# A change to a kernel

A Trainium2 kernel in raw Bass. Each change is traced through the code before it is run; then its result is given, and at the end why.

## The inputs

From the reference program:

~~~python
kernel_name = 'mk_seq_preln_d2_jaxref_r8_26b24a'
~~~

The reference program's inputs, by name, type and shape:

~~~text
L0_attn_x: float32 [2, 1024, 128]
L0_attn_ln_scale: float32 [128]
L0_attn_ln_bias: float32 [128]
L0_attn_Wq: float32 [128, 1024]
L0_attn_Wkv: float32 [128, 512]
L0_attn_qn_scale: float32 [64]
L0_attn_qn_bias: float32 [64]
L0_attn_kn_scale: float32 [64]
L0_attn_kn_bias: float32 [64]
L0_attn_Wout: float32 [1024, 128]
L0_ffn_W1: float32 [8, 128, 512]
L0_ffn_b1: float32 [8, 512]
L0_ffn_W2: float32 [8, 512, 128]
L0_ffn_b2: float32 [8, 128]
L0_ffn_Wr: float32 [128, 8]
L0_ffn_br: float32 [8]
L0_ffn_gamma: float32 [128]
L0_ffn_beta: float32 [128]
L1_attn_key_in: float32 [256, 4, 128]
L1_attn_value_in: float32 [256, 4, 128]
L1_attn_ln_g: float32 [128]
L1_attn_ln_b: float32 [128]
L1_attn_Wu: float32 [256, 128]
L1_attn_bu: float32 [256]
L1_attn_Wv: float32 [256, 128]
L1_attn_bv: float32 [256]
L1_attn_Wb: float32 [128, 128]
L1_attn_bb: float32 [128]
L1_attn_qqw: float32 [128]
L1_attn_qqb: float32 [128]
L1_attn_qkw: float32 [128]
L1_attn_qkb: float32 [128]
L1_attn_lqw: float32 [128]
L1_attn_lqb: float32 [128]
L1_attn_lkw: float32 [128]
L1_attn_lkb: float32 [128]
L1_attn_Wo: float32 [128, 256]
L1_attn_bo: float32 [128]
L1_attn_w_rel: float32 [127]
L1_ffn_w_gate: int32 [384, 128]
L1_ffn_w_up: int32 [384, 128]
L1_ffn_w_down: int32 [128, 384]
~~~

## The kernel

This version passes the check below. Parts that the changes do not touch are left out, as marked.

~~~python
from contextlib import ExitStack
import numpy as np
import concourse.bass as bass
from concourse import mybir
F32 = mybir.dt.float32
F32R = mybir.dt.float32r
I32 = mybir.dt.int32
U32 = mybir.dt.uint32
ALU = mybir.AluOpType
ACT = mybir.ActivationFunctionType
AX_X = mybir.AxisListType.X
P = 128
BATCH, SEQ, DIM = 2, 1024, 128
TILES = SEQ // P
HEADS, GROUPS, DH = 16, 4, 64
INNER, KV = HEADS * DH, GROUPS * DH
# ... lines 17 to 20 left out
EH, S = 256, 128
UVB = 2 * EH + S
CHUNK = 64
# ... lines 24 to 26 left out
LN_EPS, ATT_EPS = 1e-5, 1e-6
# ... lines 28 to 31 left out
SLOTS = GROUPS * SEQ // QB
LAG = 5
ADDED = 5
ADDS = ADDED + 1
K_AT, V_AT, Q_AT, U_AT = 0, KV, 2 * KV, 2 * KV + INNER
PROJ = U_AT + INNER
LOG_EXP = 6
T = 4
# ... lines 40 to 42 left out
LNS = 4 * CHUNKS
W_UVB, W_O, W_GATE, W_UP, W_DOWN, W_TILES = 0, 5, 7, 10, 13, 16
# ... lines 45 to 50 left out
def over_last(t, n):
    return t.unsqueeze(2).broadcast_to([t.shape[0], t.shape[1], n])
# ... lines 53 to 58 left out
        def sem(name):
            return ctx.enter_context(nc.semaphore(name))
# ... lines 61 to 80 left out
def first_layer(nc, a, xv, x, ident, wt, psum, sb, sem, c):
    with ExitStack() as own:
        def mine(name, shape, dt=F32):
            return sb(name, shape, dt, own)
        wproj = mine("wproj", [P, PROJ])
# ... lines 86 to 90 left out
        firsts = mine("firsts", [P, 2, HEADS])
        aln_s = mine("aln_s", [P, 1])
        aln_b = mine("aln_b", [P, 1])
# ... lines 94 to 100 stand in the diff
        eps = mine("eps", [P, 1])
        xnt = mine("xnt", [P, BATCH, SEQ])
# ... lines 103 to 106 left out
        vb = mine("vb", [P, GROUPS, TILES, DH])
# ... lines 108 to 119 left out
        ksq = [spare(0)[:, i * 2 * KV:(i + 1) * 2 * KV] for i in range(2)]
        kn = [spare(1 + i).rearrange("p (h t d) -> p h t d", t=2, d=DH) for i in range(2)]
        qsq = spare(7)
        u_kept_at = [spare(3 + i).rearrange("p (h d) -> p h d", d=DH) for i in range(2)]
        qn = [spare(5 + i) for i in range(2)]
        folding = spare(6).rearrange("p (h d) -> p h d", d=DH)
        xn = [(spare(7), xnt[:, 1, :])[b].rearrange("p (j d) -> p j d", d=DIM) for b in range(BATCH)]
# ... lines 127 to 129 left out
        x_in = [sem(f"x_in{b}") for b in range(BATCH)]
# ... lines 131 to 139 left out
        w_float = sem("w_float")
        w_turned = sem("w_turned")
        w_kept = sem("w_kept")
        dve_step = sem("dve_step")
        pool_step = sem("pool_step")
# ... lines 145 to 150 stand in the diff
        wk_centred = sem("wk_centred")
        wq_centred = sem("wq_centred")
        cross_made = sem("cross_made")
        scaled_made = sem("scaled_made")
        firsts_made = sem("firsts_made")
# ... lines 156 to 158 left out
        ksq_made = sem("ksq_made")
        v_made = sem("v_made")
# ... lines 161 to 163 left out
        kn_made = sem("kn_made")
        k_turned = sem("k_turned")
        kh_made = sem("kh_made")
        kl_made = sem("kl_made")
        q_projected = sem("q_projected")
        u_projected = sem("u_projected")
        qsq_made = sem("qsq_made")
        qsum_made = sem("qsum_made")
# ... lines 172 to 179 stand in the diff
        scored = sem("scored")
        part_made = sem("part_made")
# ... lines 182 to 195 left out
        x_added = sem("x_added")
# ... lines 197 to 203 left out
        biases = [a["L1_attn_bu"][0:P], a["L1_attn_bu"][P:EH], a["L1_attn_bv"][0:P], a["L1_attn_bv"][P:EH], a["L1_attn_bb"]]
        small += [(c["uvb_bias"][:, e:e + 1], column(v)) for e, v in enumerate(biases)]
# ... lines 206 to 216 stand in the diff
        key_scores = [[banks(2 + 2 * u + h, 1) for h in range(2)] for u in range(2)]
        outp = banks(6, 1)
        sums = banks(7, 1)
# ... lines 220 to 228 left out
        def _(sp):
            for h in range(2):
                sp.dma_start(x[:, 0, h * T:(h + 1) * T], xv[0][:, h * T:(h + 1) * T]).then_inc(x_in[0], 16)
            sp.dma_start(wproj[:, K_AT:K_AT + KV], a["L0_attn_Wkv"][:, 0:KV]).then_inc(wkv_in, 16)
            sp.dma_start(wproj[:, V_AT:V_AT + KV], a["L0_attn_Wkv"][:, KV:2 * KV]).then_inc(wkv_in, 16)
            sp.dma_start(wproj[:, Q_AT:Q_AT + INNER], a["L0_attn_Wq"]).then_inc(wq_in, 16)
# ... lines 235 to 257 left out
        def _(pool):
            steps = [0]
            def link(ins):
                steps[0] += 1
                ins.then_inc(pool_step, 1)
                pool.wait_ge(pool_step, steps[0])
            pool.memset(eps[:, :], ATT_EPS).then_inc(marks_made, 1)
# ... lines 265 to 269 left out
            pool.wait_ge(ident_made, 1)
            pool.wait_ge(marks_made, 3)
# ... lines 272 to 296 stand in the diff
                    pool.wait_ge(rate_step, done + rates[0])
                pool.wait_ge(qsum_made, n + 1)
                follow(pool.tensor_scalar(q[:, 3, :], q[:, 0, :], -0.5 / DH, -0.5 * ATT_EPS, ALU.mult, ALU.add))
                pool.wait_ge(q_guess, n + 1)
                follow(pool.tensor_tensor(q[:, 3, :], q[:, 3, :], q[:, 2, :], ALU.mult))
# ... lines 302 to 321 stand in the diff
                    for u in range(1, ADDED + 1):
# ... lines 323 to 330 left out
                    if m < SLOTS - 1:
                        pool.wait_ge(pool_added, ADDS * n + ADDED)
                        pool.wait_ge(tail_made, 2 * (n + 1 - b))
                        pool.tensor_tensor(to, to, tail, ALU.add).then_inc(pool_added, 1)
        @block.tensor
        def _(pe):
            def turn_x(b, first, end):
                for j in range(first, end):
                    last = pe.transpose(banks(0, 2)[:, j * P:(j + 1) * P], xn[b][:, j, :], ident[:, :])
                last.then_inc(xn_turned, 1)
            def turn_w(first, end):
                for t in range(first, end):
                    last = pe.transpose(banks(0, 2)[:, (t - first) * P:(t - first + 1) * P], raw[:, t * P:(t + 1) * P], ident[:, :])
                last.then_inc(w_turned, 1)
            def project(b, j, to, first):
                return pe.matmul(to, xnt[:, b, j * P:(j + 1) * P], wproj[:, first:first + to.shape[1]], start=True, stop=True)
            def keys_values(b, s):
# ... lines 348 to 363 stand in the diff
                elif b:
                    pe.wait_ge(part_made, 8 * SLOTS * b)
                else:
                    pe.wait_ge(xnt_made, 2)
# ... lines 368 to 372 left out
            def norms(b, j):
                n = TILES * b + j
# ... lines 375 to 382 stand in the diff
                    last = project(b, j, qc_at[:, k * 512:(k + 1) * 512], Q_AT + k * 512)
                last.then_inc(q_projected, 1)
# ... lines 385 to 396 stand in the diff
                    last = project(b, j, u_at[:, k * 512:(k + 1) * 512], U_AT + k * 512)
# ... lines 398 to 410 stand in the diff
            def unit_scores(n, k):
# ... lines 412 to 414 left out
                t, hp = divmod(pair, PAIRS)
# ... lines 416 to 422 stand in the diff
                    pe.wait_ge(part_made, 8 * n + k)
# ... lines 424 to 428 left out
            def tile_scores(n, kt):
# ... lines 430 to 432 left out
                    pe.wait_ge(max_placed[n % 2], 16 * 8 * (n // 2 + 1))
# ... lines 434 to 440 stand in the diff
                for k, (key, query) in enumerate(((kh, qh), (kh, ql), (kl, qh))):
# ... lines 442 to 458 left out
            def add_up(n):
                if n:
                    pe.wait_ge(x_added, n)
# ... lines 462 to 482 left out
            def attention(b, end):
                for ph in range(LAG, end):
                    m, k = divmod(ph, 4)
# ... lines 486 to 492 stand in the diff
                    if m < SLOTS:
                        unit_scores(SLOTS * b + m, 2 * k + 1)
                    m, k = divmod(ph - LAG - 1, 4)
# ... lines 496 to 498 left out
                    m, k = divmod(ph - LAG - 5, 4)
                    if 0 <= m < SLOTS and k == 0:
# ... lines 501 to 535 stand in the diff
            turn_x(0, 0, T)
            pe.wait_ge(xn_made[0], 2)
            turn_x(0, T, TILES)
            pe.wait_ge(wk_centred, 1)
            pe.wait_ge(wkv_in, 32)
# ... lines 541 to 553 stand in the diff
            turn_keys(1, 0)
            keys_values(1, 2)
            turn_keys(1, 1)
# ... lines 557 to 563 stand in the diff
        def _(act):
# ... lines 565 to 569 left out
            def keep_x(b, first, end):
                act.activation(xnt[:, b, first * P:end * P], banks(0, 2)[:, first * P:end * P], ACT.Identity,
                               bias=aln_b[:, 0:1], scale=aln_s[:, 0:1]).then_inc(xnt_made, 1)
            def square_keys(b, s):
                n = STEPS * b + s
# ... lines 575 to 584 stand in the diff
                act.wait_ge(ksum_made, n + 1)
                act.activation(r[:, 1, :], r[:, 0, :], ACT.Ln, bias=eps[:, 0:1], scale=1.0 / DH).then_inc(k_log, 1)
                act.wait_ge(k_log, n + 1)
                act.activation(r[:, 2, :], r[:, 1, :], ACT.Exp, scale=-0.5).then_inc(k_guess, 1)
            def high_keys(b, s):
                n = STEPS * b + s
                act.wait_ge(k_turned, n + 1)
                act.activation(kh[:, :, s * QB:(s + 1) * QB], k_turn_at.rearrange("p (g q) -> p g q", g=GROUPS), ACT.Copy).then_inc(kh_made, 1)
            def square_queries(b, j):
                n = TILES * b + j
                act.wait_ge(q_projected, n + 1)
                if j:
                    act.wait_ge(qsum_made, n)
                act.activation(qsq, qc_at, ACT.Square).then_inc(qsq_made, 1)
# ... lines 599 to 606 stand in the diff
                r = q_rate[:, j % 2]
                act.wait_ge(qsum_made, n + 1)
                act.activation(r[:, 1, :], r[:, 0, :], ACT.Ln, bias=eps[:, 0:1], scale=1.0 / DH).then_inc(q_log, 1)
                act.wait_ge(q_log, n + 1)
                act.activation(r[:, 2, :], r[:, 1, :], ACT.Exp, scale=-0.5).then_inc(q_guess, 1)
            def high_queries(b, j):
                n = TILES * b + j
                act.wait_ge(q_turned, n + 1)
                if n == 0:
                    act.wait_ge(shift_made, 1)
                act.activation(qh[:, :, j * P:(j + 1) * P], q_turn_at.rearrange("p (h q) -> p h q", q=P), ACT.Identity, bias=q_bias[:, 0:1])\
                    .then_inc(qh_made, 1)
            def keep_w(first, end):
                act.activation(wt[:, first * P:end * P], banks(0, 2), ACT.Copy).then_inc(w_kept, 1)
            def exps(n, kt):
                b, m = divmod(n, SLOTS)
                if m:
                    act.wait_ge(pv_made, TILES * (n - 1) + kt + 1)
                    if kt <= ADDED:
                        act.wait_ge(pool_added, ADDS * (n - 1) + max(kt, 1))
                    else:
                        act.wait_ge(tail_made, 2 * (n - b))
                for h in range(2):
                    act.wait_ge(key_scored, 2 * (TILES * n + kt) + h + 1)
                    act.activation(pt[kt][:, h, :], key_scores[kt % 2][h], ACT.Exp).then_inc(exp_made, 1)
            def keep_out(n):
# ... lines 633 to 635 left out
                act.activation(ot, outp, ACT.Copy).then_inc(out_kept, 1)
            def invert(n):
# ... lines 638 to 640 left out
                act.activation(rinv, sums, ACT.Ln).then_inc(log_made, 1)
# ... lines 642 to 666 stand in the diff
                    m, k = divmod(ph - LAG - 5, 4)
                    if 0 <= m < SLOTS and k == 0:
# ... lines 669 to 690 stand in the diff
            act.wait_ge(pool_added, ADDS * (SLOTS - 1) + 1)
            square_keys(1, 0)
# ... lines 693 to 702 left out
            guess_keys(1, 2)
            high_keys(1, 1)
            square_keys(1, 3)
# ... lines 706 to 712 stand in the diff
        def _(dve):
            steps = [0]
            def link(ins):
                steps[0] += 1
                ins.then_inc(dve_step, 1)
                dve.wait_ge(dve_step, steps[0])
            def moments(b, first, end):
                for j in range(first, end):
                    last = dve.bn_stats(stats[:, j, :], x[:, b, j, :])
                link(last)
                for j in range(first, end):
                    last = dve.bn_aggr(mv[:, j, :], stats[:, j, :])
                link(last)
            def variances(b):
# ... lines 727 to 733 stand in the diff
                mean = wmean[:, 0:heads]
                link(dve.tensor_reduce(mean, w, AX_X, ALU.add))
                link(dve.tensor_scalar(mean, mean, 1.0 / DH, None, ALU.mult))
                dve.tensor_tensor(w, w, over_last(mean, DH), ALU.subtract).then_inc(made, 1)
# ... lines 738 to 743 left out
            def shifts():
                dve.wait_ge(cross_made, 1)
                for h in range(2):
                    dve.tensor_scalar(shift[:, h, 1:], cross[:, 1, 1:], cross[:, 1, 0:1], None, ALU.subtract)
                    last = dve.tensor_reduce(shift[:, h, 0:1], cross[:, 3, :], AX_X, ALU.add)
                link(last)
# ... lines 750 to 767 stand in the diff
                dve.wait_ge(ksq_made, n + 1)
                if s >= 2:
                    dve.wait_ge(kn_made, n - 1)
                dve.tensor_reduce(k_rate[:, s % 2, 0, :], ksq[s % 2].rearrange("p (h d) -> p h d", d=DH), AX_X, ALU.add).then_inc(ksum_made, 1)
# ... lines 772 to 783 stand in the diff
                at = slice(s * QB, (s + 1) * QB)
                dve.tensor_tensor(kl[:, :, at], k_turn_at.rearrange("p (g q) -> p g q", g=GROUPS), kh[:, :, at].bitcast(F32), ALU.subtract)\
                   .then_inc(kl_made, 1)
# ... lines 787 to 804 stand in the diff
                at = slice(j * P, (j + 1) * P)
                dve.scalar_tensor_tensor(out=ql[:, :, at], in0=q_turn_at.rearrange("p (h q) -> p h q", q=P), scalar=q_bias[:, 0:1],
                                         in1=qh[:, :, at].bitcast(F32), op0=ALU.add, op1=ALU.subtract).then_inc(ql_made, 1)
            def largest(n, k):
                pair, half = divmod(k, 2)
                to = part[:, pair % 2, :, :]
# ... lines 811 to 813 left out
                dve.tensor_reduce(to[:, half, :], scores.rearrange("p (h k) -> p h k", h=2), AX_X, ALU.max, negate=True)\
                   .then_inc(part_made, 1)
                if half:
                    if k == 1 and n >= 2:
                        dve.wait_ge(max_placed[n % 2], 16 * 8 * (n // 2))
                    dve.wait_ge(part_made, 8 * n + k + 1)
                    dve.tensor_reduce(nmx[n % 2][:, pair, :], to.rearrange("p f h -> p h f"), AX_X, ALU.min).then_inc(max_made, 1)
            def add_tail(n, h):
# ... lines 822 to 825 left out
                dve.tensor_tensor(tail[:, h, :], pt[TILES - 2][:, h, :], pt[TILES - 1][:, h, :], ALU.add).then_inc(tail_made, 1)
            def correct(n, step):
# ... lines 828 to 830 left out
                else:
                    dve.wait_ge(fix_made, 2 * n + 1)
                    dve.scalar_tensor_tensor(out=sums, in0=sums, scalar=2.0, in1=rinv, op0=ALU.subtract, op1=ALU.mult).then_inc(fix_made, 1)
            def scale(n):
# ... lines 835 to 837 left out
            def add(n):
# ... lines 839 to 841 left out
                if n:
# ... lines 843 to 866 stand in the diff
                    if mine_at < SLOTS:
                        largest(SLOTS * b + mine_at, 2 * mine_k)
# ... lines 869 to 878 left out
                    if k == 2 and 0 <= m < SLOTS:
# ... lines 880 to 885 stand in the diff
            variances(0)
# ... lines 887 to 889 left out
            dve.wait_ge(root_made, 1)
            normalise(0, 0, T)
            normalise(0, T, TILES)
            mark_keys()
# ... lines 894 to 915 stand in the diff
            dve.wait_ge(pool_added, ADDS * (SLOTS - 1) + 2)
            mark_keys()
            sum_keys(1, 0)
            add(SLOTS - 2)
# ... lines 920 to 929 stand in the diff
            add(SLOTS - 1)
# ... lines 931 to 936 stand in the diff
def rest(nc, a, x, ident, wt, psum, sb, sem, out, c, turn):
    gamma, beta, bo, ones, br, wr = c["gamma"], c["beta"], c["bo"], c["ones_square"], c["br"], c["wr"]
    with ExitStack() as own:
        def mine(name, shape, dt=F32):
            return sb(name, shape, dt, own)
        stats = mine("stats", [P, LNS, T, 6])
        mv = mine("mv", [P, LNS, T, 2])
# ... lines 944 to 972 left out
        var_made = sem("var2_made")
# ... lines 974 to 984 left out
        up_in = [sem(f"up_in{b}") for b in range(BATCH)]
        b1_in = [sem(f"b1_in{b}") for b in range(BATCH)]
        down_in = [sem(f"down_in{b}") for b in range(BATCH)]
# ... lines 988 to 1059 left out
        def _(sp):
# ... lines 1061 to 1071 left out
            for n, ch in enumerate(PAIRED):
                b, h = batch_half(ch)
                sp.wait_ge(x_final, n + 1)
                sp.dma_start(out[b].rearrange("(p j) d -> p j d", j=TILES)[:, T * h:T * (h + 1), :], xc(ch)).then_inc(stored, 16)
            sp.wait_ge(stored, 16 * CHUNKS)
        @block.gpsimd
        def _(pool):
# ... lines 1079 to 1081 left out
            def root(k, both=False):
                roots[0] += 1
                pool.wait_ge(var_made, roots[0])
                flat = inv[:, k, 0:2 if both else 1, :].rearrange("p s t -> p (s t)")
                pool.tensor_tensor(flat, flat, half_power[:, 0:2 * T if both else T], ALU.pow).then_inc(inv_made, 1)
            def shortcut(ch):
# ... lines 1088 to 1090 left out
                pool.tensor_tensor(minus[:, ch, :], mv[:, k, :, 0], inv[:, k, 0, :], ALU.mult).then_inc(pool_step, 1)
                pool.tensor_tensor(xb[:, ch, :, :], xc(ch), over_mid(bo[:, :], T), ALU.add).then_inc(pool_step, 1)
                pool.wait_ge(pool_step, 1 + 4 * ch + 2)
                pool.tensor_scalar(minus[:, ch, :], minus[:, ch, :], -1.0, 0.0, ALU.mult, ALU.add).then_inc(pool_step, 1)
# ... lines 1095 to 1099 left out
                pool.tensor_tensor(xb[:, ch, :, :], xb[:, ch, :, :], yb[:, :, :], ALU.add).then_inc(short_made, 1)
# ... lines 1101 to 1109 left out
            for ch in range(CHUNKS):
                pool.tensor_tensor(xb[:, ch, :, :], xc(ch), over_mid(beta[:, :], T), ALU.add).then_inc(beta_added, 1)
# ... lines 1112 to 1251 left out
        def _(act):
# ... lines 1253 to 1274 left out
            def relus(h):
                for i, n in enumerate((0, 2, 1)):
# ... lines 1277 to 1279 left out
                    act.activation(kern[:, n, :], other(OTHER.index(("dots", 4 * h + i + 1))), ACT.Relu, bias=c["rel"][:, n:n + 1],
                                   scale=1.0 / CHUNK).then_inc(relu_made, 1)
# ... lines 1282 to 1317 left out
        def _(dve):
            steps = [0]
            def link(ins):
                steps[0] += 1
                ins.then_inc(step, 1)
                dve.wait_ge(step, steps[0])
            def moments(k, rows, eps, outer=0.0):
                for t in range(T):
                    last = dve.bn_stats(stats[:, k, t, :], rows[:, t, :])
                link(last)
                for t in range(T):
                    last = dve.bn_aggr(mv[:, k, t, :], stats[:, k, t, :])
                link(last)
                last = dve.tensor_scalar(inv[:, k, 0, :], mv[:, k, :, 1], eps, None, ALU.add)
                if outer:
                    last = dve.tensor_scalar(inv[:, k, 1, :], mv[:, k, :, 1], 1.0 + outer, outer * eps, ALU.mult, ALU.add)
                last.then_inc(var_made, 1)
            def normalise(k, rows, ch, which=0):
                dve.wait_ge(inv_made, k + 1)
                for t in range(T):
                    last = dve.tensor_scalar(y0[:, ch, t, :], rows[:, t, :], mv[:, k, t, 0:1], inv[:, k, which, t:t + 1], ALU.subtract, ALU.mult)
                last.then_inc(rows_made, 1)
# ... lines 1340 to 1512 left out
~~~

## The check

Each version is built for the chip and then run in the instruction-level simulator with its race detector on. The run must end, and the outputs must be finite and agree with the reference within bounds. A version can fail by a data race, a semaphore race, a deadlock, NaN or inf, wrong values, a read of memory that it has not written, or a refusal by the build. The simulator fills memory that was never written with NaN and refuses most reads of bytes that still belong to an earlier tile.

## Change 1, to the kernel above

~~~diff
--- before.py
+++ after.py
@@ -94,7 +94,7 @@
         q_bias = mine("q_bias", [P, 1])
         stats = mine("stats1", [P, TILES, 6])
         mv = mine("mv1", [P, TILES, 2])
-        st = mine("st", [P, BATCH, 2, TILES])
+        st = mine("st", [P, BATCH, 5, TILES])
         root_power = mine("root_power", [P, TILES])
         k_rate = mine("k_rate", [P, 2, 5, 2 * GROUPS])
         q_rate = mine("q_rate", [P, 2, 5, HEADS])
@@ -145,6 +145,8 @@
         rate_step = sem("rate_step")
         var_made = sem("var_made")
         root_made = sem("root_made")
+        x_log = sem("x_log")
+        x_guess = sem("x_guess")
         xn_made = [sem(f"xn_made{b}") for b in range(BATCH)]
         xn_turned = sem("xn_turned")
         xnt_made = sem("xnt_made")
@@ -172,8 +174,8 @@
         q_log = sem("q_log")
         q_guess = sem("q_guess")
         u_kept = sem("u_kept")
-        qn_first = sem("qn_first")
-        qn_last = sem("qn_last")
+        twin_made = sem("twin_made")
+        qn_made = sem("qn_made")
         q_turned = sem("q_turned")
         qh_made = sem("qh_made")
         ql_made = sem("ql_made")
@@ -206,11 +208,11 @@
         small += [(c["qk_cols"][:, n:n + 1], column(a[f"L1_attn_{v}"])) for n, v in enumerate(("qqw", "qkw", "qqb", "qkb"))]
         N_RAW = 7
         STEPS = TILES // 2
-        DIRECT = TILES // 2
         def banks(first, n):
             return psum[:, first * 512:(first + n) * 512]
-        def kv_at(s):
-            return [banks(2 + 2 * (s % 2) + i, 1) for i in range(2)]
+        def kv_at(b, s):
+            first = (2, 4, 6, 6) if b == 0 else (2, 4, 2, 4)
+            return [banks(first[s] + i, 1) for i in range(2)]
         k_turn_at = banks(0, 2)
         qc_at, u_at, q_turn_at = banks(2, 2), banks(4, 2), banks(6, 2)
         scores = banks(0, 2)
@@ -272,25 +274,23 @@
             def root(b):
                 pool.wait_ge(var_made, b + 1)
                 pool.tensor_tensor(st[:, b, 1, :], st[:, b, 0, :], root_power[:, :], ALU.pow).then_inc(root_made, 1)
-            def fold():
-                centred = wproj[:, Q_AT:Q_AT + INNER].rearrange("p (h d) -> p h d", d=DH)
-                folded = wproj[:, U_AT:U_AT + INNER].rearrange("p (h d) -> p h d", d=DH)
+            def scale_first():
                 pool.wait_ge(cross_made, 1)
                 pool.wait_ge(wq_centred, 1)
                 pool.tensor_tensor(folding, centred, over_mid(cross[:, 2, :], HEADS), ALU.mult).then_inc(scaled_made, 1)
+            def scale_rest():
                 pool.tensor_tensor(folded, centred, over_mid(cross[:, 0, :], HEADS), ALU.mult).then_inc(scaled_made, 1)
-                pool.wait_ge(firsts_made, 1)
+            def take_first():
+                pool.wait_ge(firsts_made, 2)
                 link(pool.tensor_tensor(folded, folded, over_last(firsts[:, 1, :], DH), ALU.subtract))
                 pool.tensor_scalar(folded[:, :, 0], firsts[:, 0, :], 1.0, 0.0, ALU.mult, ALU.add).then_inc(w_folded, 1)
-            def normalise(b):
-                pool.wait_ge(root_made, b + 1)
-                for j in range(TILES):
-                    last = pool.tensor_scalar(xn[b][:, j, :], x[:, b, j, :], mv[:, j, 0:1], st[:, b, 1, j:j + 1], ALU.subtract, ALU.mult)
-                last.then_inc(xn_made[b], 1)
+            def twin(b, s):
+                pool.wait_ge(kn_made, STEPS * b + s + 1)
+                pool.tensor_scalar(kn[s % 2][:, :, 1, :], kn[s % 2][:, :, 0, :], 1.0, 0.0, ALU.mult, ALU.add).then_inc(twin_made, 1)
             def rate(j, n):
                 q = q_rate[:, j % 2]
                 rates = [0]
-                done = 5 * (n - DIRECT * (n // TILES + 1))
+                done = 5 * n
                 def follow(ins):
                     rates[0] += 1
                     ins.then_inc(rate_step, 1)
@@ -302,20 +302,34 @@
                 follow(pool.tensor_tensor(q[:, 3, :], q[:, 3, :], q[:, 2, :], ALU.mult))
                 follow(pool.tensor_scalar(q[:, 3, :], q[:, 3, :], 1.0, 1.5, ALU.mult, ALU.add))
                 follow(pool.tensor_tensor(q[:, 4, :], q[:, 3, :], q[:, 2, :], ALU.mult))
+            def normal(b, j):
+                n = TILES * b + j
+                rate(j, n)
+                pool.wait_ge(u_kept, n + 1)
+                if j >= 2:
+                    pool.wait_ge(q_turned, n - 1)
+                pool.tensor_tensor(qn[j % 2].rearrange("p (h d) -> p h d", d=DH), u_kept_at[j % 2], over_last(q_rate[:, j % 2, 4, :], DH), ALU.mult)\
+                    .then_inc(qn_made, 1)
+            centred = wproj[:, Q_AT:Q_AT + INNER].rearrange("p (h d) -> p h d", d=DH)
+            folded = wproj[:, U_AT:U_AT + INNER].rearrange("p (h d) -> p h d", d=DH)
             root(0)
-            fold()
+            scale_first()
+            twin(0, 0)
+            scale_rest()
+            twin(0, 1)
+            take_first()
+            twin(0, 2)
+            normal(0, 0)
             pool.wait_ge(r_in, 16 * N_RAW)
             pool.tensor_scalar(raw[:, W_GATE * P:], rawi[:, :], SCALE1, 0.0, ALU.mult, ALU.add).then_inc(w_float, 1)
-            root(1)
-            normalise(1)
+            twin(0, 3)
             for b in range(BATCH):
-                for j in range(DIRECT, TILES):
-                    n = TILES * b + j
-                    rate(j, n)
-                    pool.wait_ge(u_kept, DIRECT * b + j - DIRECT + 1)
-                    pool.wait_ge(q_turned, n - 1)
-                    pool.tensor_tensor(qn[j % 2].rearrange("p (h d) -> p h d", d=DH), u_kept_at[j % 2], over_last(q_rate[:, j % 2, 4, :], DH), ALU.mult)\
-                        .then_inc(qn_last, 1)
+                if b:
+                    for s in range(STEPS):
+                        twin(b, s)
+                    normal(b, 0)
+                for j in range(1, TILES):
+                    normal(b, j)
                 for m in range(SLOTS):
                     n = SLOTS * b + m
                     to = acc[n % 2]
@@ -348,16 +362,17 @@
                 n = STEPS * b + s
                 if b and s < 2:
                     pe.wait_ge(exp_made, 2 * TILES * SLOTS * b)
-                if s >= 2:
-                    pe.wait_ge(kn_made, n - 1)
-                    pe.wait_ge(v_made, n - 1)
-                for first, to in zip((K_AT, V_AT), kv_at(s)):
+                if s == 3 or (b and s == 2):
+                    before = n if b == 0 else n - 1
+                    pe.wait_ge(kn_made, before)
+                    pe.wait_ge(v_made, before)
+                for first, to in zip((K_AT, V_AT), kv_at(b, s)):
                     for j in range(2):
                         last = project(b, 2 * s + j, to[:, j * KV:(j + 1) * KV], first)
                     last.then_inc(k_projected, 1)
             def turn_keys(b, s):
                 n = STEPS * b + s
-                pe.wait_ge(kn_made, n + 1)
+                pe.wait_ge(twin_made, n + 1)
                 if s:
                     pe.wait_ge(kh_made, n)
                     pe.wait_ge(kl_made, n)
@@ -375,8 +390,9 @@
                 if j:
                     pe.wait_ge(qsq_made, n)
                 else:
-                    pe.wait_ge(kn_made, STEPS * (b + 1) - 1)
-                    pe.wait_ge(v_made, STEPS * (b + 1) - 1)
+                    last_step = 0 if b == 0 else 2
+                    pe.wait_ge(kn_made, STEPS * b + last_step + 1)
+                    pe.wait_ge(v_made, STEPS * b + last_step + 1)
                 if n == 0:
                     pe.wait_ge(wq_centred, 1)
                 for k in range(2):
@@ -385,12 +401,11 @@
             def folded(b, j):
                 n = TILES * b + j
                 if j == 0:
-                    pe.wait_ge(kn_made, STEPS * (b + 1))
-                    pe.wait_ge(v_made, STEPS * (b + 1))
-                elif j <= DIRECT:
-                    pe.wait_ge(qn_first, DIRECT * b + j)
+                    last_step = 1 if b == 0 else 3
+                    pe.wait_ge(kn_made, STEPS * b + last_step + 1)
+                    pe.wait_ge(v_made, STEPS * b + last_step + 1)
                 else:
-                    pe.wait_ge(u_kept, DIRECT * b + j - DIRECT)
+                    pe.wait_ge(u_kept, n)
                 if n == 0:
                     pe.wait_ge(w_folded, 1)
                 for k in range(2):
@@ -398,13 +413,15 @@
                 last.then_inc(u_projected, 1)
             def turn_queries(b, j):
                 n = TILES * b + j
-                if j < DIRECT:
-                    pe.wait_ge(qn_first, DIRECT * b + j + 1)
-                else:
-                    pe.wait_ge(qn_last, DIRECT * b + j - DIRECT + 1)
+                pe.wait_ge(qn_made, n + 1)
                 if j:
                     pe.wait_ge(qh_made, n)
                     pe.wait_ge(ql_made, n)
+                elif b:
+                    pe.wait_ge(x_added, SLOTS * b)
+                else:
+                    pe.wait_ge(kn_made, STEPS)
+                    pe.wait_ge(v_made, STEPS)
                 for h in range(HEADS // 2):
                     last = pe.transpose(q_turn_at[:, h * P:(h + 1) * P], qn[j % 2][:, h * P:(h + 1) * P], ident[:, :])
                 last.then_inc(q_turned, 1)
@@ -416,7 +433,7 @@
                 if m == 0 and k == 0:
                     pe.wait_ge(kh_made, STEPS * (b + 1))
                     pe.wait_ge(kl_made, STEPS * (b + 1))
-                    pe.wait_ge(xnt_made, 3)
+                    pe.wait_ge(w_kept, 2)
                 if k == 0 and g == 0:
                     pe.wait_ge(qh_made, TILES * b + 2 * at + 2)
                 if n or k:
@@ -434,7 +451,7 @@
                 if m == 0 and kt == 0:
                     pe.wait_ge(qsq_made, TILES * (b + 1))
                 if m == 0 and kt == 1:
-                    pe.wait_ge(u_kept, DIRECT * (b + 1))
+                    pe.wait_ge(u_kept, TILES * (b + 1))
                 if TILES * n + kt >= 2:
                     pe.wait_ge(exp_made, 2 * (TILES * n + kt - 1))
                 keys = slice(kt * P, (kt + 1) * P)
@@ -486,7 +503,7 @@
                     if m < SLOTS:
                         unit_scores(SLOTS * b + m, 2 * k)
                     m, k = divmod(ph - LAG, 4)
-                    if m < SLOTS:
+                    if m < SLOTS and ph > LAG:
                         tile_scores(SLOTS * b + m, 2 * k)
                         tile_scores(SLOTS * b + m, 2 * k + 1)
                     m, k = divmod(ph, 4)
@@ -501,35 +518,22 @@
                         add_up(SLOTS * b + m)
                     if 0 <= m < SLOTS and k == 3:
                         project_out(SLOTS * b + m)
-            def produce(b):
-                def extra(j):
-                    if b == 0 and j == 0:
-                        pe.wait_ge(w_float, 1)
-                        pe.wait_ge(kh_made, STEPS)
-                        pe.wait_ge(kl_made, STEPS)
-                        turn_w(0, 8)
-                    if b == 0 and j == 1:
-                        pe.wait_ge(w_kept, 1)
-                        turn_w(8, W_TILES)
-                    if b == 0 and j == 2:
-                        pe.wait_ge(w_kept, 2)
+                    if b == 0 and ph == 4 * SLOTS + 3:
+                        pe.wait_ge(part_made, 8 * SLOTS)
                         pe.wait_ge(xn_made[1], 1)
                         turn_x(1, 0, TILES)
-                for j in range(TILES):
+            def produce(b):
+                for j in range(T, TILES):
                     norms(b, j)
-                    if j == 0:
-                        turn_keys(b, STEPS - 1)
-                    if j >= DIRECT:
-                        unit_scores(SLOTS * b, 2 * (j - DIRECT))
-                    if j >= 2:
-                        turn_queries(b, j - 2)
+                    unit_scores(SLOTS * b, 2 * (j - T))
+                    turn_queries(b, j - 2)
                     folded(b, j)
-                    extra(j)
-                    if j >= DIRECT:
-                        unit_scores(SLOTS * b, 2 * (j - DIRECT) + 1)
+                    unit_scores(SLOTS * b, 2 * (j - T) + 1)
                 turn_queries(b, TILES - 2)
                 unit_scores(SLOTS * b + 1, 0)
                 unit_scores(SLOTS * b + 1, 1)
+                tile_scores(SLOTS * b, 0)
+                tile_scores(SLOTS * b, 1)
                 turn_queries(b, TILES - 1)
             pe.wait_ge(ident_made, 1)
             pe.wait_ge(xn_made[0], 1)
@@ -541,13 +545,31 @@
             pe.wait_ge(xnt_made, 1)
             keys_values(0, 0)
             keys_values(0, 1)
+            keys_values(0, 2)
             turn_keys(0, 0)
-            keys_values(0, 2)
+            norms(0, 0)
             turn_keys(0, 1)
+            folded(0, 0)
             keys_values(0, 3)
+            norms(0, 1)
             turn_keys(0, 2)
+            folded(0, 1)
+            norms(0, 2)
+            turn_keys(0, 3)
+            folded(0, 2)
+            turn_queries(0, 0)
+            pe.wait_ge(w_float, 1)
+            pe.wait_ge(kh_made, STEPS)
+            pe.wait_ge(kl_made, STEPS)
+            turn_w(0, 8)
+            norms(0, 3)
+            turn_queries(0, 1)
+            folded(0, 3)
+            pe.wait_ge(w_kept, 1)
+            turn_w(8, W_TILES)
             produce(0)
             attention(0, 4 * SLOTS + LAG + 1)
+            pe.wait_ge(xnt_made, 3)
             keys_values(1, 0)
             keys_values(1, 1)
             add_up(SLOTS - 1)
@@ -557,7 +579,17 @@
             project_out(SLOTS - 1)
             keys_values(1, 3)
             turn_keys(1, 2)
-            pe.wait_ge(x_added, SLOTS)
+            norms(1, 0)
+            folded(1, 0)
+            turn_keys(1, 3)
+            norms(1, 1)
+            folded(1, 1)
+            norms(1, 2)
+            turn_queries(1, 0)
+            folded(1, 2)
+            norms(1, 3)
+            turn_queries(1, 1)
+            folded(1, 3)
             produce(1)
             attention(1, 4 * SLOTS + LAG + 9)
         @block.scalar
@@ -575,10 +607,10 @@
                 act.wait_ge(k_projected, 2 * n + 1)
                 if s >= 2:
                     act.wait_ge(ksum_made, n - 1)
-                act.activation(ksq[s % 2], kv_at(s)[0], ACT.Square).then_inc(ksq_made, 1)
+                act.activation(ksq[s % 2], kv_at(b, s)[0], ACT.Square).then_inc(ksq_made, 1)
             def keep_values(b, s):
                 act.wait_ge(k_projected, 2 * (STEPS * b + s) + 2)
-                act.activation(vb[:, :, 2 * s:2 * s + 2, :], kv_at(s)[1].rearrange("p (j g d) -> p g j d", j=2, d=DH), ACT.Copy).then_inc(v_made, 1)
+                act.activation(vb[:, :, 2 * s:2 * s + 2, :], kv_at(b, s)[1].rearrange("p (j g d) -> p g j d", j=2, d=DH), ACT.Copy).then_inc(v_made, 1)
             def guess_keys(b, s):
                 n = STEPS * b + s
                 r = k_rate[:, s % 2]
@@ -599,8 +631,8 @@
             def keep_folded(b, j):
                 n = TILES * b + j
                 act.wait_ge(u_projected, n + 1)
-                if j >= DIRECT + 2:
-                    act.wait_ge(qn_last, DIRECT * b + j - DIRECT - 1)
+                if n >= 2:
+                    act.wait_ge(qn_made, n - 1)
                 act.activation(u_kept_at[j % 2].rearrange("p h d -> p (h d)"), u_at, ACT.Copy).then_inc(u_kept, 1)
             def guess_queries(b, j):
                 n = TILES * b + j
@@ -642,25 +674,14 @@
                 act.wait_ge(log_made, n + 1)
                 act.activation(rinv, rinv, ACT.Exp, scale=-1.0).then_inc(rinv_made, 1)
             def produce(b):
-                for j in range(TILES):
+                for j in range(T, TILES):
                     square_queries(b, j)
-                    if j == 0:
-                        high_keys(b, STEPS - 1)
-                    if j >= 2:
-                        high_queries(b, j - 2)
-                    if j >= DIRECT:
-                        keep_folded(b, j)
+                    high_queries(b, j - 2)
+                    keep_folded(b, j)
                     guess_queries(b, j)
-                    if b == 0 and j == 0:
-                        act.wait_ge(w_turned, 1)
-                        keep_w(0, 8)
-                    if b == 0 and j == 1:
-                        act.wait_ge(w_turned, 2)
-                        keep_w(8, W_TILES)
-                    if b == 0 and j == 2:
-                        act.wait_ge(xn_turned, 3)
-                        keep_x(1, 0, TILES)
                 high_queries(b, TILES - 2)
+                exps(SLOTS * b, 0)
+                exps(SLOTS * b, 1)
                 high_queries(b, TILES - 1)
             def attention(b, end):
                 for ph in range(LAG, end):
@@ -669,22 +690,58 @@
                         keep_out(SLOTS * b + m)
                     if 0 <= m < SLOTS and k == 1:
                         invert(SLOTS * b + m)
+                    if b == 0 and ph == 4 * SLOTS + 2:
+                        act.wait_ge(var_made, 2)
+                        act.activation(st[:, 1, 3, :], st[:, 1, 0, :], ACT.Ln).then_inc(x_log, 1)
+                        act.wait_ge(x_log, 1)
+                        act.activation(st[:, 1, 2, :], st[:, 1, 3, :], ACT.Exp, scale=-0.5).then_inc(x_guess, 1)
                     m, k = divmod(ph - LAG, 4)
-                    if m < SLOTS:
+                    if m < SLOTS and ph > LAG:
                         exps(SLOTS * b + m, 2 * k)
                         exps(SLOTS * b + m, 2 * k + 1)
+                    if b == 0 and ph == 4 * SLOTS + 4:
+                        act.wait_ge(xn_turned, 3)
+                        keep_x(1, 0, TILES)
             act.wait_ge(marks_made, 3)
             act.wait_ge(aln_in, 32)
             act.wait_ge(xn_turned, 1)
             keep_x(0, 0, T)
             act.wait_ge(xn_turned, 2)
             keep_x(0, T, TILES)
-            for s in range(STEPS):
-                square_keys(0, s)
-                keep_values(0, s)
-                guess_keys(0, s)
-                if s:
-                    high_keys(0, s - 1)
+            square_keys(0, 0)
+            keep_values(0, 0)
+            guess_keys(0, 0)
+            square_keys(0, 1)
+            keep_values(0, 1)
+            guess_keys(0, 1)
+            square_keys(0, 2)
+            keep_values(0, 2)
+            guess_keys(0, 2)
+            high_keys(0, 0)
+            square_queries(0, 0)
+            high_keys(0, 1)
+            keep_folded(0, 0)
+            guess_queries(0, 0)
+            square_keys(0, 3)
+            keep_values(0, 3)
+            guess_keys(0, 3)
+            square_queries(0, 1)
+            high_keys(0, 2)
+            keep_folded(0, 1)
+            guess_queries(0, 1)
+            square_queries(0, 2)
+            high_keys(0, 3)
+            keep_folded(0, 2)
+            guess_queries(0, 2)
+            high_queries(0, 0)
+            act.wait_ge(w_turned, 1)
+            keep_w(0, 8)
+            square_queries(0, 3)
+            high_queries(0, 1)
+            keep_folded(0, 3)
+            guess_queries(0, 3)
+            act.wait_ge(w_turned, 2)
+            keep_w(8, W_TILES)
             produce(0)
             attention(0, 4 * SLOTS + LAG + 1)
             act.wait_ge(pv_made, TILES * (SLOTS - 1) + 2)
@@ -706,7 +763,21 @@
             keep_values(1, 3)
             guess_keys(1, 3)
             high_keys(1, 2)
-            act.wait_ge(x_added, SLOTS)
+            square_queries(1, 0)
+            high_keys(1, 3)
+            keep_folded(1, 0)
+            guess_queries(1, 0)
+            square_queries(1, 1)
+            keep_folded(1, 1)
+            guess_queries(1, 1)
+            square_queries(1, 2)
+            high_queries(1, 0)
+            keep_folded(1, 2)
+            guess_queries(1, 2)
+            square_queries(1, 3)
+            high_queries(1, 1)
+            keep_folded(1, 3)
+            guess_queries(1, 3)
             produce(1)
             attention(1, 4 * SLOTS + LAG + 9)
         @block.vector
@@ -727,7 +798,7 @@
                 dve.tensor_scalar(st[:, b, 0, :], mv[:, :, 1], 1.0 + ATT_EPS, ATT_EPS * LN_EPS, ALU.mult, ALU.add).then_inc(var_made, 1)
             def normalise(b, first, end):
                 for j in range(first, end):
-                    last = dve.tensor_scalar(xn[b][:, j, :], x[:, b, j, :], mv[:, j, 0:1], st[:, b, 1, j:j + 1], ALU.subtract, ALU.mult)
+                    last = dve.tensor_scalar(xn[b][:, j, :], x[:, b, j, :], mv[:, j, 0:1], st[:, b, (1, 4)[b], j:j + 1], ALU.subtract, ALU.mult)
                 last.then_inc(xn_made[b], 1)
             def centre(first, heads, made):
                 w = wproj[:, first:first + heads * DH].rearrange("p (h d) -> p h d", d=DH)
@@ -750,18 +821,19 @@
                 dve.wait_ge(ident_made, 1)
                 link(dve.tensor_tensor(diagonal, shift[:, :, :].rearrange("p h d -> p (h d)"), ident[:, :], ALU.mult))
                 dve.tensor_reduce(q_bias[:, 0:1], diagonal, AX_X, ALU.add).then_inc(shift_made, 1)
+            def first_sums():
+                dve.wait_ge(scaled_made, 1)
+                dve.tensor_reduce(firsts[:, 0, :], folding, AX_X, ALU.add).then_inc(firsts_made, 1)
             def first_columns():
-                dve.wait_ge(scaled_made, 1)
-                dve.tensor_reduce(firsts[:, 0, :], folding, AX_X, ALU.add)
                 dve.wait_ge(scaled_made, 2)
                 dve.tensor_copy(firsts[:, 1, :], wproj[:, U_AT:U_AT + INNER].rearrange("p (h d) -> p h d", d=DH)[:, :, 0]).then_inc(firsts_made, 1)
             def mark_keys():
                 for i in range(2):
-                    last = dve.memset(kn[i][:, :, :, 0], 1.0)
+                    last = dve.memset(kn[i][:, :, 0, 0], 1.0)
                 link(last)
-            def newton(r):
-                link(dve.scalar_tensor_tensor(out=r[:, 3, :], in0=r[:, 0, :], scalar=DH * ATT_EPS, in1=r[:, 2, :], op0=ALU.add, op1=ALU.mult))
-                link(dve.scalar_tensor_tensor(out=r[:, 3, :], in0=r[:, 3, :], scalar=-0.5 / DH, in1=r[:, 2, :], op0=ALU.mult, op1=ALU.mult))
+            def newton(r, extra, times):
+                link(dve.scalar_tensor_tensor(out=r[:, 3, :], in0=r[:, 0, :], scalar=extra, in1=r[:, 2, :], op0=ALU.add, op1=ALU.mult))
+                link(dve.scalar_tensor_tensor(out=r[:, 3, :], in0=r[:, 3, :], scalar=-0.5 * times, in1=r[:, 2, :], op0=ALU.mult, op1=ALU.mult))
                 link(dve.scalar_tensor_tensor(out=r[:, 4, :], in0=r[:, 3, :], scalar=1.5, in1=r[:, 2, :], op0=ALU.add, op1=ALU.mult))
             def sum_keys(b, s):
                 n = STEPS * b + s
@@ -772,12 +844,11 @@
             def normal_keys(b, s):
                 n = STEPS * b + s
                 dve.wait_ge(k_guess, n + 1)
-                newton(k_rate[:, s % 2])
+                newton(k_rate[:, s % 2], DH * ATT_EPS, 1.0 / DH)
                 if s >= 2:
                     dve.wait_ge(k_turned, n - 1)
-                pairs = [P, 2 * GROUPS, 2, DH - 1]
-                dve.tensor_tensor(kn[s % 2][:, :, :, 1:], kv_at(s)[0].rearrange("p (h d) -> p h d", d=DH)[:, :, 1:].unsqueeze(2).broadcast_to(pairs),
-                                  k_rate[:, s % 2, 4, :].unsqueeze(2).unsqueeze(3).broadcast_to(pairs), ALU.mult).then_inc(kn_made, 1)
+                dve.tensor_tensor(kn[s % 2][:, :, 0, 1:], kv_at(b, s)[0].rearrange("p (h d) -> p h d", d=DH)[:, :, 1:],
+                                  over_last(k_rate[:, s % 2, 4, :], DH - 1), ALU.mult).then_inc(kn_made, 1)
             def low_keys(b, s):
                 n = STEPS * b + s
                 dve.wait_ge(kh_made, n + 1)
@@ -787,18 +858,9 @@
             def sum_queries(b, j):
                 n = TILES * b + j
                 dve.wait_ge(qsq_made, n + 1)
-                if j >= DIRECT + 2:
-                    dve.wait_ge(qn_last, DIRECT * b + j - DIRECT - 1)
+                if n >= 2:
+                    dve.wait_ge(qn_made, n - 1)
                 dve.tensor_reduce(q_rate[:, j % 2, 0, :], qsq.rearrange("p (h d) -> p h d", d=DH), AX_X, ALU.add).then_inc(qsum_made, 1)
-            def normal_queries(b, j):
-                n = TILES * b + j
-                dve.wait_ge(q_guess, n + 1)
-                newton(q_rate[:, j % 2])
-                dve.wait_ge(u_projected, n + 1)
-                if j >= 2:
-                    dve.wait_ge(q_turned, n - 1)
-                dve.tensor_tensor(qn[j % 2].rearrange("p (h d) -> p h d", d=DH), u_at.rearrange("p (h d) -> p h d", d=DH),
-                                  over_last(q_rate[:, j % 2, 4, :], DH), ALU.mult).then_inc(qn_first, 1)
             def low_queries(b, j):
                 n = TILES * b + j
                 dve.wait_ge(qh_made, n + 1)
@@ -843,24 +905,19 @@
                     dve.wait_ge(x_added, n)
                 dve.tensor_tensor(at, at, sums[:, 0:QB].rearrange("p (t d) -> p t d", d=DIM), ALU.subtract).then_inc(x_added, 1)
             def produce(b):
-                for j in range(TILES):
+                for j in range(T, TILES):
                     sum_queries(b, j)
-                    if j == 0:
-                        low_keys(b, STEPS - 1)
-                    if j >= DIRECT:
-                        largest(SLOTS * b, 2 * (j - DIRECT))
-                    if j >= 2:
-                        low_queries(b, j - 2)
-                    if j < DIRECT:
-                        normal_queries(b, j)
-                    else:
-                        largest(SLOTS * b, 2 * (j - DIRECT) + 1)
+                    largest(SLOTS * b, 2 * (j - T))
+                    low_queries(b, j - 2)
+                    largest(SLOTS * b, 2 * (j - T) + 1)
+                largest(SLOTS * b + 1, 0)
                 low_queries(b, TILES - 2)
-                largest(SLOTS * b + 1, 0)
                 largest(SLOTS * b + 1, 1)
+                largest(SLOTS * b + 1, 2)
                 low_queries(b, TILES - 1)
+                largest(SLOTS * b + 1, 3)
             def attention(b, end):
-                for ph in range(LAG, end):
+                for ph in range(LAG + 1, end):
                     mine_at, mine_k = divmod(ph, 4)
                     m, k = divmod(ph - LAG - 5, 4)
                     n = SLOTS * b + m
@@ -880,6 +937,13 @@
                         scale(n)
                     if k == 3 and -1 <= m < SLOTS - 2:
                         add_tail(n + 1, 1)
+                    if b == 0 and ph == 4 * SLOTS:
+                        moments(1, 0, TILES)
+                        variances(1)
+                    if b == 0 and ph == 4 * SLOTS + 2:
+                        dve.wait_ge(x_guess, 1)
+                        newton(st[:, 1], 0.0, 1.0)
+                        normalise(1, 0, TILES)
             for h in range(2):
                 dve.wait_ge(x_in[0], 16 * 2)
                 moments(0, h * T, (h + 1) * T)
@@ -894,22 +958,28 @@
             dve.wait_ge(wq_in, 16)
             dve.wait_ge(wk_centred, 1)
             centre(Q_AT, HEADS, wq_centred)
-            shifts()
             sum_keys(0, 0)
             normal_keys(0, 0)
             sum_keys(0, 1)
             normal_keys(0, 1)
+            sum_keys(0, 2)
+            first_sums()
+            first_columns()
+            normal_keys(0, 2)
             low_keys(0, 0)
-            first_columns()
-            sum_keys(0, 2)
-            normal_keys(0, 2)
+            sum_queries(0, 0)
             low_keys(0, 1)
             sum_keys(0, 3)
+            shifts()
             normal_keys(0, 3)
+            sum_queries(0, 1)
             low_keys(0, 2)
+            sum_queries(0, 2)
+            low_keys(0, 3)
+            low_queries(0, 0)
+            sum_queries(0, 3)
+            low_queries(0, 1)
             dve.wait_ge(x_in[1], 16)
-            moments(1, 0, TILES)
-            variances(1)
             produce(0)
             attention(0, 4 * SLOTS + LAG + 1)
             dve.wait_ge(pv_made, TILES * (SLOTS - 1) + 3)
@@ -920,10 +990,10 @@
             normal_keys(1, 0)
             sum_keys(1, 1)
             normal_keys(1, 1)
-            low_keys(1, 0)
             correct(SLOTS - 1, 0)
             correct(SLOTS - 1, 1)
             scale(SLOTS - 1)
+            low_keys(1, 0)
             sum_keys(1, 2)
             normal_keys(1, 2)
             low_keys(1, 1)
@@ -931,6 +1001,13 @@
             sum_keys(1, 3)
             normal_keys(1, 3)
             low_keys(1, 2)
+            sum_queries(1, 0)
+            low_keys(1, 3)
+            sum_queries(1, 1)
+            sum_queries(1, 2)
+            low_queries(1, 0)
+            sum_queries(1, 3)
+            low_queries(1, 1)
             produce(1)
             attention(1, 4 * SLOTS + LAG + 11)
             dve.wait_ge(shared_in, 16 * len(small))
~~~

### Trace

1. The diff, hunk by hunk:
- `st` grows from 2 to 5 rows.
- New semaphores `x_log`, `x_guess`, `twin_made` and `qn_made`. `qn_first` and `qn_last` go.
- `kv_at(b, s)`: batch 0 uses banks 2-3, 4-5, 6-7, 6-7. Batch 1 uses 2-3, 4-5, 2-3, 4-5.
- Pool: `fold` is split in three, `twin` copies the second key half, and `normal` handles every query tile.
- PE: changed waits in `keys_values`, `turn_keys`, `norms`, `folded`, `turn_queries`, `unit_scores` and `tile_scores`. `turn_x(1, ...)` moves into attention, and the opening and batch 1 orders are new.
- ACT: new orders, the Ln/Exp pair on `st`, and early `exps`.
- DVE: `newton` is generalised, `normal_queries` is removed, `moments(1)`/`normalise(1)` move to phases 64 and 66, and `shifts` runs later.

2. `st` and the new inverse root. `variances(1)` writes row 0 and raises `var_made` to 2. ACT waits 2, writes row 3, waits `x_log` 1, writes row 2 and raises `x_guess`. DVE waits 1, and `newton(st[:, 1], 0.0, 1.0)` fills row 3, then row 4 as (1.5 - 0.5·v·g²)·g, each linked. `normalise` takes row 4 for b = 1. Every row is written before it is read, and 96 extra bytes per partition... corrected: 2·3·8·4 = 192 bytes, which is small.

3. Key twins. Does `twin` overwrite a half that PE still reads? `twin(0, 2)` waits `kn_made` 3. DVE's `normal_keys(0, 2)` waited `k_turned` 1, so `turn_keys(0, 0)` has finished with `kn[0]`. In the other direction, `turn_keys` waits `twin_made` n + 1, so `k_turned` also covers the twin's read. Column 0 of half 1 comes from the `mark_keys` column in half 0. This closes.

4. PSUM reuse. `keys_values(0, 3)` refills banks 6-7 after `kn_made` 3 and `v_made` 3. `norms(0, 0)` takes 2-3 after counts of 1, and `folded(0, 0)` takes 4-5 after counts of 2. `turn_queries(0, 0)` takes 6-7 after counts of 4. Batch 1: step 2 waits 5, step 3 waits 6, `norms(1, 0)` 7, `folded(1, 0)` 8, and `turn_queries(1, 0)` `x_added` 16. Each count names the last reader of its banks.

5. Inputs of the moved projections. Who guarantees `xnt` for `keys_values(0, 2)`? ACT writes it in two pieces: `keep_x(0, 0, T)` gives columns 0-511 and `xnt_made` 1, and `keep_x(0, T, TILES)` gives columns 512-1023 and `xnt_made` 2. PE opens with `turn_x(0, 0, T)`, `turn_x(0, T, TILES)`, waits on `wk_centred` 1 and `wkv_in` 32, then `pe.wait_ge(xnt_made, 1)`.
- Step 0 reads tiles 0 and 1, and step 1 reads tiles 2 and 3: columns 0-511, covered by 1.
- Step 2 calls `project(0, 4, ...)` and `project(0, 5, ...)`, columns 512-767, which belong to the second piece.

6. Is a wait for 2 reached first? The one at hand is in `turn_keys`: for b = 0 and s = 0, `else: pe.wait_ge(xnt_made, 2)`. Formerly the order was steps 0, 1, `turn_keys(0, 0)`, step 2. Now it is `keys_values(0, 1)`, `keys_values(0, 2)`, `turn_keys(0, 0)`, so that wait comes after the read. Inside `keys_values`, with b = 0 and s = 2, `if b and s < 2` is false and `if s == 3 or (b and s == 2)` is false. The old `s >= 2` waits are gone too, so step 2 executes no wait at all.

7. Could another wait imply the second `keep_x`? `wk_centred` comes from DVE's `centre`, which works on `wproj` and gives no order after an ACT write. `wkv_in` is a DMA count. PE itself produces `xn_turned` 2, which precedes the ACT evacuation rather than following it. ACT's second `keep_x` waits `xn_turned` 2, and nothing that follows it returns to PE before `keys_values(0, 2)`. The Trainium skill's architecture page says that engines run in parallel and synchronise only through semaphores, and that unsynchronised access to the same memory is a hazard. The ACT write of `xnt[:, 0, 512:1024]` and the PE read of columns 512-767 are therefore unordered on every schedule.

8. Opening order, for a hang. Pool: `scale_first`, `twin(0, 0)`, `scale_rest`, `twin(0, 1)`, then `firsts_made` 2. DVE reaches `first_columns` after `sum_keys(0, 2)`, which needs `ksq_made` 3, and that comes from step 2, issued before any turn. `normal_keys(0, 2)` needs `k_turned` 1, hence `twin_made` 1, already available. `folded(0, 0)` gets `w_folded`. `turn_keys(0, 3)` needs twin 4, after `normal(0, 0)`, whose `u_kept` 1 and `q_guess` 1 come earlier on ACT. No cycle shows.

9. End of `produce`. DVE's `largest(SLOTS * b + 1, 2)` precedes `low_queries(b, 7)`. PE's `turn_queries(b, 7)` needs `ql_made` of tile 6 only, then phase 5 issues unit 2, so it proceeds. Tiles 0 and 1 of the first slot are skipped at phase `LAG` on PE and ACT and already issued in `produce`, so each is issued once. Some lines at the head of `tile_scores` are left out.

10. `turn_x(1, 0, TILES)` at phase 67 waits `part_made` 128 before overwriting banks 0-1. ACT evacuates at phase 68, and PE waits `xnt_made` 3 before `keys_values(1, 0)`. This is ordered. `rate` makes five steps per tile, which agrees with `done = 5 * n`.

11. Weighing: step 7's missing order is present whatever the timing. If ACT happens to finish first the values come out right, but the accesses still have nothing between them. If PE is early it reads unwritten columns. The race detector is expected to name the read of `xnt` in `keys_values(0, 2)` first; no hang or space fault precedes it.

Verdict before the run: it fails with a data race (chance of passing: 4 in 100).

### Result

The version failed with a data race.

~~~text
RaceCondition: Single-core race (core 0)
WRITE(xnt) without proper synchronization with prior op READ(xnt) which is PE instruction #17, but this WRITE is only synchronized with PE instructions through #8.
Prior Instruction I-1367 :  PE Matmult out=[dt.float32@psum_set+3072:[[4096, 128], [1, 256]]] in=[dt.float32@wproj_set:[[2560, 128], [1, 256]], dt.float32@xnt_set+512:[[2048, 128], [1, 128]]] start_tensor_calc=True stop_tensor_calc=True tile_size=(128, 128) tile_position=(0, 0) 
Current Instruction I-5672 : ACT Activation wait:S[xn_turned]>=2 out=[dt.float32@xnt_set+512:[[2048, 128], [1, 512]]] in=[dt.float32@psum_set+512:[[4096, 128], [1, 512]], dt.float32@aln_b_set:[[1, 128], [1, 1]], dt.float32@aln_s_set:[[1, 128], [1, 1]], 0] func=ActivationFunctionType.Identity  update:S[xnt_made]++1
~~~

## Trying a fix

Steps 5 to 7 found this: the READ is the PE Matmult at `xnt_set+512` in `keys_values(0, 2)`, the WRITE is ACT's second `keep_x` behind `xn_turned` 2. PE needs `xnt_made` 2 before that call. Batch 1 already waits for 3 before its first projection.

~~~diff
--- before.py
+++ after.py
@@ -546,4 +546,5 @@
             keys_values(0, 0)
             keys_values(0, 1)
+            pe.wait_ge(xnt_made, 2)
             keys_values(0, 2)
             turn_keys(0, 0)
~~~

Count 2 is raised by the second `keep_x`, so every later batch 0 projection follows both writes. ACT needs only `xn_turned` 2 for it, which PE raised earlier, so no cycle arises. The wait inside `turn_keys(0, 0)` becomes redundant. The remaining risk is a second fault hidden behind this early one: the new orders reuse spare tiles and PSUM banks through left-out lines. The printed counts close, so a pass is more likely than not. Chance of passing: 79 in 100.

The patched version passed the check.

The pass confirms that `xnt_made` 2 before `keys_values(0, 2)` closes the reported race and that no second fault shows in the simulator; the patched version was not run on a chip. The patch cures the fault. It gives up only an overlap of that projection with ACT's second `keep_x`, which was never safe; the earlier issue before `turn_keys(0, 0)` stays. The other hunks passed together and are not proven one by one.

## Why change 1 failed

The rule is that engines are ordered only through semaphores, as the Trainium skill's architecture page says: before a projection PE needs a wait that comes, directly or through a chain of other waits, after the write of the columns it reads.

Before the change, two things supplied this. `turn_keys(0, 0)`, with its wait for both pieces of `xnt`, stood ahead of step 2. The old `if s >= 2:` guard also made step 2 wait for `v_made` 1, which ACT raises in `keep_values(0, 0)`, after both `keep_x` calls in its queue. The change took both away. With neither, a chip could project stale or unwritten columns too (not run).

The trace in hindsight. The forecast before the run was right, and steps 5 to 7 decided it.

One step is loosely worded. Step 9 says `turn_queries(b, 7)` "needs `ql_made` of tile 6 only"; the code also waits `qn_made` for tile 7 and `qh_made` for tile 6. The conclusion does not change.

Step 9 also left the head of `tile_scores` open, as some of those lines are left out. The patched version's pass settles, for the simulator, the doubts about a hang, PSUM reuse and the key twins in steps 3, 4, 8, 9 and 10.

To carry over. When a call is moved ahead of another call on the same engine, list the waits inside the call it passes. Check that a wait still stands before the moved call that orders it, directly or through other waits, after the writes it reads, especially when its own guards are narrowed in the same change.
